# A change to a kernel

A Trainium2 kernel in raw Bass. Each change is traced through the code before it is run; then its result is given, and at the end why.

## The inputs

From the reference program:

~~~python
kernel_name = 'mk_prb_d2_jaxref_r8_7fa0b8'
~~~

The reference program's inputs, by name, type and shape:

~~~text
L0_attn_x: float32 [8, 512, 128]
L0_attn_Wk: float32 [128, 128]
L0_attn_Wq: float32 [128, 128]
L0_attn_Wv: float32 [128, 128]
L0_attn_Wo: float32 [128, 128]
L0_attn_bo: float32 [128]
L0_attn_kln_w: float32 [8]
L0_attn_kln_b: float32 [8]
L0_attn_qln_w: float32 [8]
L0_attn_qln_b: float32 [8]
L0_ffn_norm_gamma: float32 [128]
L0_ffn_slot_norm_gamma: float32 [128]
L0_ffn_slot_embeds: float32 [8, 64, 128]
L0_ffn_w1: float32 [8, 128, 512]
L0_ffn_b1: float32 [8, 512]
L0_ffn_w2: float32 [8, 512, 128]
L0_ffn_b2: float32 [8, 128]
L1_attn_w_q12: float32 [128, 256]
L1_attn_w_k12: float32 [128, 256]
L1_attn_w_v: float32 [128, 128]
L1_attn_lambda_q1: float32 [128]
L1_attn_lambda_k1: float32 [128]
L1_attn_lambda_q2: float32 [128]
L1_attn_lambda_k2: float32 [128]
L1_ffn_ln1_weight: float32 [128]
L1_ffn_ln1_bias: float32 [128]
L1_ffn_ln2_weight: float32 [128]
L1_ffn_ln2_bias: float32 [128]
L1_ffn_qkv_weight: float32 [256, 128]
L1_ffn_proj_weight: float32 [128, 128]
L1_ffn_router_weight: float32 [128, 8]
L1_ffn_moe_w1: float32 [8, 128, 512]
L1_ffn_moe_w2: float32 [8, 512, 128]
~~~

## The kernel

This version passes the check below. Parts that the changes do not touch are left out, as marked.

~~~python
from contextlib import ExitStack
import concourse.bass as bass
from concourse import mybir
ALU = mybir.AluOpType
ACT = mybir.ActivationFunctionType
F32 = mybir.dt.float32
F32R = mybir.dt.float32r
BF16 = mybir.dt.bfloat16
X = mybir.AxisListType.X
P = 128
B, T, D = 8, 512, 128
NT = T // P
TILES = B * NT
H, HD = 16, 8
ES, EXP, SLOTS = 512, 8, 64
HID = 512
NJ = HID // P
EPS = 1e-5
NEG = -1.0e30
KV, S1 = 8, 8
CAP = 1280
class Chain:
    def __init__(self, eng, sem):
        self.eng, self.sem, self.start, self.n, self.it, self.per = eng, sem, 0, 0, 0, 0
    def loop(self, it, per):
        self.start, self.n, self.it, self.per = self.start + self.n, 0, it, per
    def end_loop(self, times):
        assert self.n == self.per, (self.n, self.per)
        self.start, self.n, self.it, self.per = self.start + times * self.per, 0, 0, 0
    def link(self, ins):
        self.n += 1
        ins.then_inc(self.sem, 1)
        self.eng.wait_ge(self.sem, self.it * self.per + (self.start + self.n))
def at(half, par, per, n):
    return half * (2 * per) + (par * per + n)
G = 4
NG = H // G
SL = 32
def units(g):
    for i in range(10):
        if g < NG and i < 8:
            yield "q", g, i
        if 1 <= g <= NG and i >= 2:
            yield "k", g - 1, i - 2
def rings():
    order = [u for g in range(NG + 1) for u in units(g)]
    last = [order[-1 - (len(order) - 1 - r) % 3] for r in range(3)]
    place = {}
    for n, u in enumerate(order):
        before = order[n - 3] if n >= 3 else last[n]
        place[u] = (n % 3, before, n < 3)
    return place
RING = rings()
LAMBDA_INIT = 0.8
DSCALE = float(D) ** -0.25
DMISC = ["Y", "L", "P0", "P1", "P2", "P3", "V", "G0", "G1", "T0", "T1", "T2", "T3", "O"]
NDM = len(DMISC)
DBEFORE = {name: n + 1 for n, name in enumerate(DMISC)}
DBEFORE.update({name: DMISC.index(name) + 2 for name in ("Y", "T0", "T1", "T2", "T3")})
SEEN = ((0, 3, 4, 7), (1, 2, 5, 6))
def build(nc, x_in, wqkv_in, wo_in, bo_in, qlnw_in, qlnb_in, klnw_in, klnb_in, gam_in, sgam_in, slots_in,
# ... lines 62 to 64 left out
    with ctx:
        def sb(name, shape, dt=F32, at=None):
            return (at or ctx).enter_context(nc.sbuf_tensor(name, shape, dt))
        def sem(name):
            return ctx.enter_context(nc.semaphore(name))
        pair01 = [ctx.enter_context(nc.psum_tensor(f"banks{i}", [P, 2, 512], F32)) for i in range(4)]
        bank = [pair01[i // 2][:, i % 2, :] for i in range(8)]
        banks2 = [pair01[i][:] for i in range(3)]
        x = sb("x", [P, TILES, D])
        ident = sb("ident", [P, P])
# ... lines 75 to 78 left out
        wo = sb("wo", [P, D])
# ... lines 80 to 85 left out
        dve_own, act_own, pool_own = sem("dve_own"), sem("act_own"), sem("pool_own")
# ... lines 87 to 108 left out
        identb = Bm("identb", [P, P], BF16)
        mask_q, mask_k = Bm("mask_q", [P, P], BF16), Bm("mask_k", [P, P], BF16)
# ... lines 111 to 113 left out
        qs, ks = Bm("qs", [P, 2, NT, H * SL], F32R), Bm("ks", [P, 2, NT, H * SL], F32R)
        vp = Bm("vp", [P, 2, NT, H * SL])
        kt_ = Bm("kt", [P, 2, T], F32R)
        kp = Bm("kp", [P, NG, G, T], F32R)
        qt1, qt2 = Bm("qt1", [P, 2, T], F32R), Bm("qt2", [P, 2, T], F32R)
        mneg = Bm("mneg", [P, 2, NT, G])
        pt = Bm("pt", [P, 2, G, T])
        ot = Bm("ot", [P, 2, T])
        orc = Bm("orc", [P, NT, G])
        atok = Bm("atok", [P, NT, D])
        aT = Bm("aT", [P, T])
        B_in, B_const = sem("B_ln_in"), sem("B_constants")
        B_qk, B_bo = sem("B_qk_split"), sem("B_bo_added")
        B_mf, B_me = sem("B_misc_full"), sem("B_misc_empty")
        B_kp = [sem(f"B_kp{i}") for i in range(NG)]
        B_s1, B_mx, B_m = sem("B_scores_q"), sem("B_max"), sem("B_max_in_q")
        B_s2, B_ex = sem("B_scores_k"), sem("B_exp")
        B_pv, B_ot = sem("B_pv"), sem("B_o_in_sbuf")
        B_done = sem("B_batch_done")
        MISC = ["K0", "Q0", "K1", "Q1"]
        for g_ in range(1, 6):
            MISC += [f"Z{g_ - 1}"] if g_ <= 4 else []
            MISC += [f"O{g_ - 2}"] if g_ >= 2 else []
            MISC += [f"K{g_ + 1}", f"Q{g_ + 1}"] if g_ <= 2 else []
        MISC += ["A", "W"]
        NM = len(MISC)
        memB.close()
        memC = ctx.enter_context(ExitStack())
        C = lambda name, shape, dt=F32: sb("C_" + name, shape, dt, at=memC)
# ... lines 143 to 180 left out
        comb_dram = nc.dram_tensor("comb_dram", (B, P, 4 * T), F32, kind="Internal").ap()
# ... lines 182 to 198 left out
        qk = D1("qk", [P, 4, T])
# ... lines 200 to 254 left out
        def _(sp):
# ... lines 256 to 267 left out
            def expert_weights(pr, par):
                sp.dma_start(w1[:, par, :], w1_in[bass.ds(pr * (2 * P) + par * P, P), :]).then_inc(C_w[par], 16)
                sp.dma_start(w2[:, par, :, :], w2_in[bass.ds(pr * (2 * HID) + par * HID, HID), :].rearrange(
                    "(j p) d -> p j d", p=P)).then_inc(C_w[par], 16)
# ... lines 272 to 294 left out
            with sp.Fori(0, B) as b:
                for g in range(NG):
                    sp.wait_ge(B_me, b * NM + (MISC.index(f"K{g}") + 2))
                    for r in range(G):
                        rows = slice(SL * r, SL * r + SL)
                        sp.dma_start(kp[rows, g, r, :].bitcast(F32), kt_[rows, g % 2, :].bitcast(F32)).then_inc(B_kp[g], 16)
            sp.wait_ge(B_me, NM * B + 1)
            sp.wait_ge(B_done, B + 2)
            for dst, src in ((ln1w, ln1w_in), (ln1b, ln1b_in), (ln2w, ln2w_in), (ln2b, ln2b_in)):
                sp.dma_start(dst[:], src.partition_broadcast(P)).then_inc(D_in, 16)
            sp.dma_start(wproj[:], wproj_in).then_inc(D_in, 16)
            sp.dma_start(wr[:], wr_in).then_inc(D_in, 16)
# ... lines 307 to 324 left out
        def _(pool):
# ... lines 326 to 343 left out
            own.link(g.memset(vp[:].rearrange("p a t (h s) -> p (a t h) s", s=SL)[:, :, HD:HD + 1], 1.0))
            g.memset(kp[:].bitcast(F32), 0.0).then_inc(B_const, 1)
            pool.wait_ge(B_in, 16 * 4)
            for n in range(2):
                own.link(g.tensor_scalar(lnw[:, n * H:(n + 1) * H, :], ln8[:, n:n + 1, :].broadcast_to([P, H, HD]),
                                         float(HD) ** -0.5 if n == 0 else 1.0, 0.0, ALU.mult, ALU.add))
                own.link(g.tensor_scalar(lnb[:, n * H:(n + 1) * H, :], ln8[:, 2 + n:3 + n, :].broadcast_to([P, H, HD]),
                                         float(HD) ** -0.5 if n == 0 else 1.0, 0.0, ALU.mult, ALU.add))
            pool.wait_ge(B_const, 1)
            pool.sem_inc(B_done, 2)
            with pool.Fori(0, B // 2) as hb:
                own.loop(hb, 2 * NT * 3)
                for par in range(2):
                    pool.wait_ge(B_done, at(hb, par, 1, 1))
                    for t in range(NT):
# ... lines 359 to 375 left out
                        g.tensor_tensor(k_[:, :, HD:2 * HD], qn[:, H:2 * H, :], k_[:, :, 0:HD].bitcast(F32),
                                        ALU.subtract).then_inc(B_qk, 1)
                    xb = x[:, bass.ds(hb * (2 * NT) + par * NT, NT), :]
                    g.tensor_tensor(xb, xb, bo[:].unsqueeze(1).broadcast_to([P, NT, D]), ALU.add).then_inc(B_bo, 1)
            own.end_loop(B // 2)
            pool.wait_ge(D_sd, 1)
            own.link(g.memset(sc[:], NEG))
            pool.wait_ge(D_me, NDM * B + 2)
            pool.sem_inc(D_pv, 8)
            pool.sem_inc(D_sr, 4)
# ... lines 386 to 388 left out
                    def at4(n):
                        return at(j, par, 4, n)
# ... lines 391 to 436 left out
        def _(dve):
# ... lines 438 to 505 left out
                    def dve_max(u):
                        dve.wait_ge(C_lg, at(hb, par, 8, u + 1))
                        v.tensor_reduce(nmax[:, u % 4:u % 4 + 1], bank[2 + u % 4][:], X, ALU.max, negate=True
                                        ).then_inc(C_mx, 1)
                    def scale(u):
                        dve.wait_ge(C_ex, at(hb, par, 8, u + 1) + 4)
                        own.link(v.reciprocal(ersum[:, u % 4:u % 4 + 1], esum[:, u % 4:u % 4 + 1]))
                        v.tensor_scalar(ec[:, u % 4, :], ec[:, u % 4, :], ersum[:, u % 4:u % 4 + 1], None, ALU.mult
                                        ).then_inc(C_sc, 1)
# ... lines 515 to 534 left out
            with dve.Fori(0, EXP // 2) as pr:
                for par in range(2):
# ... lines 537 to 539 left out
                    v.tensor_scalar(pair[:, :, par * SLOTS:(par + 1) * SLOTS],
                                    bank[4 + par][:].rearrange("p (b s) -> p b s", b=B),
                                    b2[:, bass.ds(pr * 2 + par, 1)], None, ALU.add).then_inc(C_es, 1)
            dve.wait_ge(C_crs, 1)
            with dve.Fori(0, B // 2) as hb:
# ... lines 545 to 551 left out
            with dve.Fori(0, B // 2) as hb:
                own.loop(hb, 2 * NG * 3)
                for par in range(2):
                    def dve_max_q(g, i):
                        qt, hp = divmod(i, 2)
                        dve.wait_ge(B_s1, at(hb, par, 8 * NG, 8 * g + i + 1))
                        ring = RING["q", g, i][0]
                        src = banks2[ring][:, :, 0:(qt + 1) * P]
                        ins = v.tensor_reduce(mneg[:, g % 2, qt, 2 * hp:2 * hp + 2], src, X, ALU.max, negate=True)
                        ins.then_inc(B_mx, 1)
                    def dve_m_rows(g):
                        dve.wait_ge(B_mx, at(hb, par, 8 * NG, 8 * g + 8))
                        rows = qs[:, par, :, :].rearrange("p t (h s) -> p t h s", s=SL)[:, :, G * g:G * g + G, :]
                        own.link(v.tensor_copy(rows[:, :, :, 3 * HD], mneg[:, g % 2, :, :]))
                        v.tensor_tensor(rows[:, :, :, 3 * HD + 1], mneg[:, g % 2, :, :],
                                        rows[:, :, :, 3 * HD].bitcast(F32), ALU.subtract).then_inc(B_m, 1)
                    def normalise(g):
                        dve.wait_ge(B_mf, at(hb, par, NM, MISC.index(f"O{g}") + 1))
                        o = bank[6][:].rearrange("p (t h s) -> p t h s", t=NT, h=G)
                        own.link(v.reciprocal(orc[:], o[:, :, :, HD]))
                        if g == 0:
                            dve.wait_ge(B_mf, at(hb, par, NM, 0) + 1)
                        own.link(v.tensor_tensor(
                            atok[:, :, g * G * HD:(g + 1) * G * HD].rearrange("p t (h c) -> p t h c", c=HD),
                            o[:, :, :, 0:HD], orc[:].unsqueeze(3).broadcast_to([P, NT, G, HD]), ALU.mult))
                        dve.sem_inc(B_me, 1)
                    for g in range(NG + 2):
                        for i in range(8):
                            if g < NG:
                                dve_max_q(g, i)
                            if i == 3 and g >= 2:
                                normalise(g - 2)
                        if g < NG:
                            dve_m_rows(g)
                    dve.wait_ge(B_mf, at(hb, par, NM, NM))
                    dve.wait_ge(B_bo, at(hb, par, 1, 1))
                    xb = x[:, bass.ds(hb * (2 * NT) + par * NT, NT), :].rearrange("p t d -> p (t d)")
                    v.tensor_tensor(xb, bank[6][:], xb, ALU.add).then_inc(B_me, 1)
            own.end_loop(B // 2)
            dve.wait_ge(B_me, NM * B + 1)
# ... lines 592 to 629 left out
                    def dve_max2(u):
                        dve.wait_ge(D_sf, at(hb, par, 8, u + 1))
                        v.tensor_reduce(dmx[:, u % 4:u % 4 + 1], bank[2 + u % 4][:], X, ALU.max).then_inc(D_mx, 1)
# ... lines 633 to 644 left out
                    def turned_d(t):
                        dve.wait_ge(D_mf, at(hb, par, NDM, DMISC.index(f"T{t}") + 1))
                        v.tensor_copy(dfT[:, t % 2, :], bank[6][:]).then_inc(D_me, 1)
# ... lines 648 to 751 left out
            def wide(small):
                return small[:].unsqueeze(2).broadcast_to([P, TILES, EXP])
# ... lines 754 to 794 left out
        def _(act):
# ... lines 796 to 825 left out
                    def turned(k):
                        act.wait_ge(C_tp, at(hb, par, 9, k + 1) + 9)
                        src = bank[(9 * par + k) % 2][:]
                        if k == 0:
                            a.copy(xgT[:, par, :], src).then_inc(C_ta, 1)
                        else:
                            if k == 1:
                                act.wait_ge(C_cw[par], hb * 16 + 16)
                            a.copy(comb[:, par, :, (k - 1) * P:k * P],
                                   src.rearrange("p (m n) -> p m n", m=4)).then_inc(C_ta, 1)
                    def expo(u):
                        act.wait_ge(C_mx, at(hb, par, 8, u + 1))
                        act.wait_ge(C_tp, at(hb, par, 9, u + 6) if u < 4 else at(hb, par, 9, u - 2) + 9)
                        i = hb * (2 * NT) + (par * NT + u)
                        acc = csum[:, bass.ds(i, 1)] if u < 4 else esum[:, u % 4:u % 4 + 1]
                        a.activation(ec[:, u % 4, :], bank[2 + u % 4][:], ACT.Exp, bias=nmax[:, u % 4:u % 4 + 1],
                                     accum_out=acc).then_inc(C_ex, 1)
# ... lines 843 to 867 left out
            act.sem_inc(B_pv, 2)
            for g in range(NG):
                act.sem_inc(B_kp[g], 64)
            with act.Fori(0, B // 2) as hb:
                for par in range(2):
                    def misc(name):
                        act.wait_ge(B_mf, at(hb, par, NM, MISC.index(name) + 1))
                    def turned_k(g):
                        misc(f"K{g}")
                        act.wait_ge(B_kp[(g + 2) % NG], at(hb, par, 64, 64 if g < 2 else 128))
                        a.copy(kt_[:, g % 2, :], bank[6][:]).then_inc(B_me, 1)
                    def expo(g, i):
                        kt, hp = divmod(i, 2)
                        act.wait_ge(B_s2, at(hb, par, 8 * NG, 8 * g + i + 1))
                        act.wait_ge(B_pv, at(hb, par, NT * NG, NT * g + kt + 1))
                        w = T - kt * P
                        a.activation(pt[:, kt % 2, 2 * hp:2 * hp + 2, 0:w], banks2[RING["k", g, i][0]][:, :, 0:w],
                                     ACT.Exp).then_inc(B_ex, 1)
                    def turned_q(name, dst):
                        misc(name)
                        a.copy(dst, bank[6][:]).then_inc(B_me, 1)
                    def out_T(g):
                        act.wait_ge(B_pv, at(hb, par, NT * NG, NT * g + NT) + 2)
                        a.copy(ot[:, g % 2, :], bank[7][:]).then_inc(B_ot, 1)
                    for g in range(2):
                        turned_k(g)
                        turned_q(f"Q{g}", qt1[:, g % 2, :])
                    for g in range(NG + 2):
                        for i in range(10):
                            if i == 2 and 1 <= g <= NG:
                                turned_q(f"Z{g - 1}", qt2[:, (g - 1) % 2, :])
                            if i >= 2 and 1 <= g <= NG:
                                expo(g - 1, i - 2)
                            if i == 2 and g >= 2:
                                out_T(g - 2)
                            if i == 5 and 1 <= g <= 2:
                                turned_k(g + 1)
                                turned_q(f"Q{g + 1}", qt1[:, (g + 1) % 2, :])
                    turned_q("A", aT[:])
# ... lines 907 to 910 left out
            act.wait_ge(D_lam, 1)
            a.activation(lms[:, 2:4], lms[:, 0:2], ACT.Exp).then_inc(D_le, 1)
            act.sem_inc(D_df, 4)
            with act.Fori(0, B // 2) as hb:
                own.loop(hb, 2 * 8)
                for par in range(2):
                    def out_of(name, dst, src):
                        act.wait_ge(D_mf, at(hb, par, NDM, DMISC.index(name) + 1))
                        a.copy(dst, src).then_inc(D_me, 1)
# ... lines 920 to 967 left out
        def _(pe):
# ... lines 969 to 1071 left out
            pe.sem_inc(B_ex, 8 * NG)
            pe.sem_inc(B_me, 1)
            pe.sem_inc(B_ot, 1)
            pe.wait_ge(B_const, 1)
            with pe.Fori(0, B // 2) as hb:
                for par in range(2):
                    def misc(name, blocks, turn=True):
                        pe.wait_ge(B_me, at(hb, par, NM, MISC.index(name) + 1))
                        for n, blk in enumerate(blocks):
                            ins = t_.transpose(bank[6][:, n * P:(n + 1) * P], blk, ident[:])
                        ins.then_inc(B_mf, 1)
                    def token_blocks(src, g):
                        return [src[:, par, t, g * P:(g + 1) * P].bitcast(F32) for t in range(NT)]
                    def free_ring(unit):
                        ring, (kind, g, i), across = RING[unit]
                        n = 8 * g + i + 1
                        if across:
                            assert kind == "k"
                            pe.wait_ge(B_ex, at(hb, par, 8 * NG, n))
                        elif kind == "k":
                            pe.wait_ge(B_ex, at(hb, par, 8 * NG, n) + 8 * NG)
                        else:
                            pe.wait_ge(B_mx, at(hb, par, 8 * NG, n))
                        return ring
                    def scores_q(g, i):
                        qt, hp = divmod(i, 2)
                        ring = free_ring(("q", g, i))
                        if i == 0:
                            pe.wait_ge(B_me, at(hb, par, NM, MISC.index(f"Q{g}") + 1) + 1)
                            pe.wait_ge(B_kp[g], at(hb, par, 64, 64) + 64)
                        for h in range(2):
                            dst = banks2[ring][:, h, 0:(qt + 1) * P]
                            t_.matmul(dst, qt1[:, g % 2, qt * P:(qt + 1) * P], kp[:, g, 2 * hp + h, 0:(qt + 1) * P],
                                      start=True, stop=False)
                            ins = t_.matmul(banks2[ring][:, h, qt * P:(qt + 1) * P], identb[:], mask_q[:],
                                            start=False, stop=True)
                        ins.then_inc(B_s1, 1)
                    def scores_k(g, i):
                        kt, hp = divmod(i, 2)
                        ring = free_ring(("k", g, i))
                        if i == 0:
                            pe.wait_ge(B_me, at(hb, par, NM, MISC.index(f"Z{g}") + 1) + 1)
                        for h in range(2):
                            dst = banks2[ring][:, h, 0:T - kt * P]
                            t_.matmul(dst, kp[:, g, 2 * hp + h, kt * P:(kt + 1) * P], qt2[:, g % 2, kt * P:T],
                                      start=True, stop=False)
                            ins = t_.matmul(banks2[ring][:, h, 0:P], identb[:], mask_k[:], start=False, stop=True)
                        ins.then_inc(B_s2, 1)
                    def weigh_values(g, kt):
                        pe.wait_ge(B_ex, at(hb, par, 8 * NG, 8 * g + 2 * kt + 2) + 8 * NG)
                        if kt == 0:
                            pe.wait_ge(B_ot, at(hb, par, NG, g + 1))
                        for r in range(G):
                            h = G * g + r
                            ins = t_.matmul(bank[7][SL * r:SL * r + SL, kt * P:T], vp[:, par, kt, SL * h:SL * h + SL],
                                            pt[:, kt % 2, r, 0:T - kt * P], start=(kt == 0), stop=(kt == NT - 1))
                        ins.then_inc(B_pv, 1)
                    pe.wait_ge(B_qk, at(hb, par, NT, NT))
                    for g in range(2):
                        misc(f"K{g}", token_blocks(ks, g))
                        misc(f"Q{g}", token_blocks(qs, g))
                    for g in range(NG + 2):
                        for i in range(10):
                            if g < NG and i < 8:
                                scores_q(g, i)
                            if i == 1 and 1 <= g <= NG:
                                pe.wait_ge(B_m, at(hb, par, NG, g))
                                misc(f"Z{g - 1}", token_blocks(qs, g - 1))
                            if i >= 2 and 1 <= g <= NG:
                                scores_k(g - 1, i - 2)
                            if i == 2 and g >= 2:
                                weigh_values(g - 2, NT - 1)
                            if i == 4 and g >= 2:
                                pe.wait_ge(B_ot, at(hb, par, NG, g - 1) + 1)
                                misc(f"O{g - 2}", [ot[:, g % 2, t * P:(t + 1) * P] for t in range(NT)])
                            if i == 5 and 1 <= g <= 2:
                                misc(f"K{g + 1}", token_blocks(ks, g + 1))
                                misc(f"Q{g + 1}", token_blocks(qs, g + 1))
                            if i in (5, 7, 9) and 1 <= g <= NG:
                                weigh_values(g - 1, (i - 5) // 2)
                    misc("A", [atok[:, t, :] for t in range(NT)])
                    pe.wait_ge(B_me, at(hb, par, NM, NM) )
                    for t in range(NT):
                        ins = t_.matmul(bank[6][:, t * P:(t + 1) * P], aT[:, t * P:(t + 1) * P], wo[:],
                                        start=True, stop=True)
                    ins.then_inc(B_mf, 1)
                    pe.sem_inc(B_done, 1)
            pe.wait_ge(B_me, NM * B + 1)
# ... lines 1160 to 1162 left out
            with pe.Fori(0, B // 2) as hb:
                for par in range(2):
                    def misc(name, work):
                        n = DMISC.index(name)
                        pe.wait_ge(D_me, at(hb, par, NDM, DBEFORE[name]))
                        work().then_inc(D_mf, 1)
                    def turn(bk, blocks):
                        for n, blk in enumerate(blocks):
                            ins = t_.transpose(bank[bk][:, n * P:(n + 1) * P], blk, ident[:])
                        return ins
# ... lines 1173 to 1192 left out
                    def difference(t):
                        pe.wait_ge(D_df, at(hb, par, NT, t + 1) + 4)
                        misc(f"T{t}", lambda: turn(6, [pr_[:, 2 * (t % 2), m * P:(m + 1) * P] for m in range(NT)]))
# ... lines 1196 to 1304 left out
def kernel(**inputs):
# ... lines 1306 to 1310 left out
    args = {k: nc.dram_tensor(k, v.shape, mybir.dt.from_np(v.dtype), kind="ExternalInput").ap()
            for k, v in arrays.items()}
    out = nc.dram_tensor("out", (B * T, D), F32, kind="ExternalOutput").ap()
# ... lines 1314 to 1317 left out
~~~

## The check

Each version is built for the chip and then run in the instruction-level simulator with its race detector on. The run must end, and the outputs must be finite and agree with the reference within bounds. A version can fail by a data race, a semaphore race, a deadlock, NaN or inf, wrong values, a read of memory that it has not written, or a refusal by the build. The simulator fills memory that was never written with NaN and refuses most reads of bytes that still belong to an earlier tile.

## Change 1, to the kernel above

~~~diff
--- before.py
+++ after.py
@@ -36,21 +36,69 @@
 G = 4
 NG = H // G
 SL = 32
-def units(g):
-    for i in range(10):
-        if g < NG and i < 8:
-            yield "q", g, i
-        if 1 <= g <= NG and i >= 2:
-            yield "k", g - 1, i - 2
-def rings():
-    order = [u for g in range(NG + 1) for u in units(g)]
-    last = [order[-1 - (len(order) - 1 - r) % 3] for r in range(3)]
-    place = {}
-    for n, u in enumerate(order):
-        before = order[n - 3] if n >= 3 else last[n]
-        place[u] = (n % 3, before, n < 3)
-    return place
-RING = rings()
+AHEAD = 12.5
+PG = 2 * NG
+def item_times():
+    for g in range(PG):
+        for i in range(8):
+            yield 8 * g + i, ("q", g, i)
+            yield 8 * g + i + 11.3, ("k", g, i)
+        for kt in range(NT):
+            yield 8 * g + 2 * kt + 14.5, ("pv", g, kt)
+        yield 8 * g - 11.2, ("K", g, 0)
+        yield 8 * g - 4.8, ("Q", g, 0)
+        yield 8 * g + 9.6, ("Z", g, 0)
+        yield 8 * g + 22.4, ("O", g, 0)
+        if g % NG == NG - 1:
+            yield 8 * g + 21.5, ("D", g, 0)
+            yield 8 * g + 24.0, ("A", g, 0)
+            yield 8 * g + 28.0, ("W", g, 0)
+def round_order():
+    items, early = [], set()
+    for time, item in item_times():
+        if time < AHEAD:
+            time += 8 * PG
+            early.add(item)
+        items.append((time, item))
+    return [item for _, item in sorted(items)], early
+ORDER, EARLY = round_order()
+STREAMS = {
+    "q": [x for x in ORDER if x[0] == "q"], "k": [x for x in ORDER if x[0] == "k"],
+    "pv": [x for x in ORDER if x[0] == "pv"], "ot": [x for x in ORDER if x[0] == "pv" and x[2] == NT - 1],
+    "rows": [x for x in ORDER if x[0] == "q" and x[2] == 7],
+    "misc": [x for x in ORDER if x[0] in "KQZOAW"],
+    **{f"K{g}": [x for x in ORDER if x[0] == "K" and x[1] % NG == g] for g in range(NG)},
+}
+def passed(stream, it, ahead, kind, g, i):
+    item = (kind, g % PG, i)
+    names = STREAMS[stream]
+    back = ahead + g // PG - (item in EARLY)
+    return it * len(names) + ((2 + back) * len(names) + names.index(item) + 1)
+UNITS = [x for x in ORDER if x[0] in "qk"]
+def pair_of_banks(unit):
+    return UNITS.index(unit) % 3
+def place_before(names, item, step, first):
+    n = names.index(item)
+    if first:
+        earlier = [x for x in names[n % step:n:step] if x in EARLY]
+        return (earlier[-1], False) if earlier else (None, False)
+    if n >= step:
+        return names[n - step], False
+    return names[-1 - (len(names) - 1 - n) % step], True
+class Skip:
+    def __init__(self, eng, sem, stream, times=1):
+        self.eng, self.sem, self.names, self.times = eng, sem, STREAMS[stream], times
+        self.past(-len(self.names))
+    def past(self, given):
+        n = given
+        while n < len(self.names) and (n < 0 or self.names[n] not in EARLY):
+            n += 1
+        if n > given:
+            if given > 0:
+                self.eng.wait_ge(self.sem, self.times * (len(self.names) + given))
+            self.eng.sem_inc(self.sem, self.times * (n - given))
+    def after(self, item):
+        self.past(self.names.index(item) + 1)
 LAMBDA_INIT = 0.8
 DSCALE = float(D) ** -0.25
 DMISC = ["Y", "L", "P0", "P1", "P2", "P3", "V", "G0", "G1", "T0", "T1", "T2", "T3", "O"]
@@ -130,13 +178,7 @@
         B_s2, B_ex = sem("B_scores_k"), sem("B_exp")
         B_pv, B_ot = sem("B_pv"), sem("B_o_in_sbuf")
         B_done = sem("B_batch_done")
-        MISC = ["K0", "Q0", "K1", "Q1"]
-        for g_ in range(1, 6):
-            MISC += [f"Z{g_ - 1}"] if g_ <= 4 else []
-            MISC += [f"O{g_ - 2}"] if g_ >= 2 else []
-            MISC += [f"K{g_ + 1}", f"Q{g_ + 1}"] if g_ <= 2 else []
-        MISC += ["A", "W"]
-        NM = len(MISC)
+        B_end = sem("B_over")
         memB.close()
         memC = ctx.enter_context(ExitStack())
         C = lambda name, shape, dt=F32: sb("C_" + name, shape, dt, at=memC)
@@ -292,14 +334,26 @@
             for n, w in enumerate((qlnw_in, klnw_in, qlnb_in, klnb_in)):
                 sp.dma_start(ln8[:, n, :], w.partition_broadcast(P)).then_inc(B_in, 16)
             sp.wait_ge(B_const, 1)
-            with sp.Fori(0, B) as b:
-                for g in range(NG):
-                    sp.wait_ge(B_me, b * NM + (MISC.index(f"K{g}") + 2))
+            def spread_keys(it, first):
+                skips = [Skip(sp, B_kp[g], f"K{g}", 64) for g in range(NG)] if first else None
+                for item in STREAMS["misc"]:
+                    kind, g, _ = item
+                    if kind != "K" or (first and item not in EARLY):
+                        continue
+                    sp.wait_ge(B_me, passed("misc", it, item in EARLY, kind, g, 0))
                     for r in range(G):
                         rows = slice(SL * r, SL * r + SL)
-                        sp.dma_start(kp[rows, g, r, :].bitcast(F32), kt_[rows, g % 2, :].bitcast(F32)).then_inc(B_kp[g], 16)
-            sp.wait_ge(B_me, NM * B + 1)
-            sp.wait_ge(B_done, B + 2)
+                        sp.dma_start(kp[rows, g % NG, r, :].bitcast(F32), kt_[rows, g % 2, :].bitcast(F32)
+                                     ).then_inc(B_kp[g % NG], 16)
+                    if first:
+                        skips[g % NG].after(item)
+            spread_keys(-1, True)
+            with sp.Fori(0, B // 2) as it:
+                spread_keys(it, False)
+            for g in range(NG):
+                sp.wait_ge(B_kp[g], 64 * 2 * (B // 2 + 2))
+            sp.sem_inc(B_end, 1)
+            sp.wait_ge(B_end, 5)
             for dst, src in ((ln1w, ln1w_in), (ln1b, ln1b_in), (ln2w, ln2w_in), (ln2b, ln2b_in)):
                 sp.dma_start(dst[:], src.partition_broadcast(P)).then_inc(D_in, 16)
             sp.dma_start(wproj[:], wproj_in).then_inc(D_in, 16)
@@ -378,6 +432,10 @@
                     xb = x[:, bass.ds(hb * (2 * NT) + par * NT, NT), :]
                     g.tensor_tensor(xb, xb, bo[:].unsqueeze(1).broadcast_to([P, NT, D]), ALU.add).then_inc(B_bo, 1)
             own.end_loop(B // 2)
+            pool.wait_ge(B_done, B + 2)
+            pool.sem_inc(B_qk, 2 * NT)
+            pool.sem_inc(B_end, 1)
+            pool.wait_ge(B_end, 5)
             pool.wait_ge(D_sd, 1)
             own.link(g.memset(sc[:], NEG))
             pool.wait_ge(D_me, NDM * B + 2)
@@ -549,46 +607,60 @@
                         dve.wait_ge(C_op, at(hb, par, NT, t + 1) + 2 * NT)
                         v.scalar_tensor_tensor(out=xi, in0=bank[t][:, 0:D], scalar=crs[:, bass.ds(i, 1)], in1=xi,
                                                op0=ALU.mult, op1=ALU.add).then_inc(C_os, 1)
-            with dve.Fori(0, B // 2) as hb:
-                own.loop(hb, 2 * NG * 3)
-                for par in range(2):
-                    def dve_max_q(g, i):
-                        qt, hp = divmod(i, 2)
-                        dve.wait_ge(B_s1, at(hb, par, 8 * NG, 8 * g + i + 1))
-                        ring = RING["q", g, i][0]
-                        src = banks2[ring][:, :, 0:(qt + 1) * P]
-                        ins = v.tensor_reduce(mneg[:, g % 2, qt, 2 * hp:2 * hp + 2], src, X, ALU.max, negate=True)
-                        ins.then_inc(B_mx, 1)
-                    def dve_m_rows(g):
-                        dve.wait_ge(B_mx, at(hb, par, 8 * NG, 8 * g + 8))
-                        rows = qs[:, par, :, :].rearrange("p t (h s) -> p t h s", s=SL)[:, :, G * g:G * g + G, :]
-                        own.link(v.tensor_copy(rows[:, :, :, 3 * HD], mneg[:, g % 2, :, :]))
-                        v.tensor_tensor(rows[:, :, :, 3 * HD + 1], mneg[:, g % 2, :, :],
-                                        rows[:, :, :, 3 * HD].bitcast(F32), ALU.subtract).then_inc(B_m, 1)
-                    def normalise(g):
-                        dve.wait_ge(B_mf, at(hb, par, NM, MISC.index(f"O{g}") + 1))
-                        o = bank[6][:].rearrange("p (t h s) -> p t h s", t=NT, h=G)
-                        own.link(v.reciprocal(orc[:], o[:, :, :, HD]))
-                        if g == 0:
-                            dve.wait_ge(B_mf, at(hb, par, NM, 0) + 1)
-                        own.link(v.tensor_tensor(
-                            atok[:, :, g * G * HD:(g + 1) * G * HD].rearrange("p t (h c) -> p t h c", c=HD),
-                            o[:, :, :, 0:HD], orc[:].unsqueeze(3).broadcast_to([P, NT, G, HD]), ALU.mult))
-                        dve.sem_inc(B_me, 1)
-                    for g in range(NG + 2):
-                        for i in range(8):
-                            if g < NG:
-                                dve_max_q(g, i)
-                            if i == 3 and g >= 2:
-                                normalise(g - 2)
-                        if g < NG:
-                            dve_m_rows(g)
-                    dve.wait_ge(B_mf, at(hb, par, NM, NM))
-                    dve.wait_ge(B_bo, at(hb, par, 1, 1))
-                    xb = x[:, bass.ds(hb * (2 * NT) + par * NT, NT), :].rearrange("p t d -> p (t d)")
+            def dve_round(it, first):
+                skips = {"q": Skip(dve, B_mx, "q"), "rows": Skip(dve, B_m, "rows")} if first else None
+                def max_q(item):
+                    _, g, i = item
+                    qt, hp = divmod(i, 2)
+                    dve.wait_ge(B_s1, passed("q", it, item in EARLY, "q", g, i))
+                    v.tensor_reduce(mneg[:, g % 2, qt, 2 * hp:2 * hp + 2], banks2[pair_of_banks(item)][:, :, 0:(qt + 1) * P],
+                                    X, ALU.max, negate=True).then_inc(B_mx, 1)
+                def max_rows(item):
+                    _, g, i = item
+                    dve.wait_ge(B_mx, passed("q", it, item in EARLY, "q", g, i))
+                    rows = qs[:, g // NG, :, :].rearrange("p t (h s) -> p t h s", s=SL)[:, :, G * (g % NG):G * (g % NG) + G, :]
+                    own.link(v.tensor_copy(rows[:, :, :, 3 * HD], mneg[:, g % 2, :, :]))
+                    v.tensor_tensor(rows[:, :, :, 3 * HD + 1], mneg[:, g % 2, :, :],
+                                    rows[:, :, :, 3 * HD].bitcast(F32), ALU.subtract).then_inc(B_m, 1)
+                def normalise(g):
+                    dve.wait_ge(B_mf, passed("misc", it, False, "O", g, 0))
+                    o = bank[6][:].rearrange("p (t h s) -> p t h s", t=NT, h=G)
+                    own.link(v.reciprocal(orc[:], o[:, :, :, HD]))
+                    if g % NG == 0:
+                        dve.wait_ge(B_mf, passed("misc", it, False, "A", g - 1, 0))
+                    c0 = (g % NG) * G * HD
+                    own.link(v.tensor_tensor(
+                        atok[:, :, c0:c0 + G * HD].rearrange("p t (h c) -> p t h c", c=HD),
+                        o[:, :, :, 0:HD], orc[:].unsqueeze(3).broadcast_to([P, NT, G, HD]), ALU.mult))
+                    dve.sem_inc(B_me, 1)
+                def residual(g):
+                    dve.wait_ge(B_mf, passed("misc", it, False, "W", g, 0))
+                    dve.wait_ge(B_bo, at(it, g // NG, 1, 1))
+                    xb = x[:, bass.ds(it * (2 * NT) + (g // NG) * NT, NT), :].rearrange("p t d -> p (t d)")
                     v.tensor_tensor(xb, bank[6][:], xb, ALU.add).then_inc(B_me, 1)
+                for item in ORDER:
+                    kind, g, i = item
+                    if first and item not in EARLY:
+                        continue
+                    if kind == "q":
+                        max_q(item)
+                        if first:
+                            skips["q"].after(item)
+                        if i == 7:
+                            max_rows(item)
+                            if first:
+                                skips["rows"].after(item)
+                    elif kind == "O":
+                        normalise(g)
+                    elif kind == "W":
+                        residual(g)
+            dve_round(-1, True)
+            with dve.Fori(0, B // 2) as it:
+                own.loop(it, PG * 3)
+                dve_round(it, False)
             own.end_loop(B // 2)
-            dve.wait_ge(B_me, NM * B + 1)
+            dve.sem_inc(B_end, 1)
+            dve.wait_ge(B_end, 5)
             for c in range(4):
                 for i in range(8):
                     ins = v.bn_stats(bn6[:, i, :], x[:, 8 * c + i, :])
@@ -865,45 +937,48 @@
                     act.wait_ge(C_pp, pr * 2 + (q + 1) + 2)
                     a.copy(eo[:, 4 * q:4 * q + 4, bass.ds(pr, 1), :].squeeze(2),
                            bank[6 + q][:].rearrange("p (b d) -> p b d", b=4)).then_inc(C_ps, 1)
-            act.sem_inc(B_pv, 2)
-            for g in range(NG):
-                act.sem_inc(B_kp[g], 64)
-            with act.Fori(0, B // 2) as hb:
-                for par in range(2):
-                    def misc(name):
-                        act.wait_ge(B_mf, at(hb, par, NM, MISC.index(name) + 1))
-                    def turned_k(g):
-                        misc(f"K{g}")
-                        act.wait_ge(B_kp[(g + 2) % NG], at(hb, par, 64, 64 if g < 2 else 128))
-                        a.copy(kt_[:, g % 2, :], bank[6][:]).then_inc(B_me, 1)
-                    def expo(g, i):
-                        kt, hp = divmod(i, 2)
-                        act.wait_ge(B_s2, at(hb, par, 8 * NG, 8 * g + i + 1))
-                        act.wait_ge(B_pv, at(hb, par, NT * NG, NT * g + kt + 1))
-                        w = T - kt * P
-                        a.activation(pt[:, kt % 2, 2 * hp:2 * hp + 2, 0:w], banks2[RING["k", g, i][0]][:, :, 0:w],
-                                     ACT.Exp).then_inc(B_ex, 1)
-                    def turned_q(name, dst):
-                        misc(name)
-                        a.copy(dst, bank[6][:]).then_inc(B_me, 1)
-                    def out_T(g):
-                        act.wait_ge(B_pv, at(hb, par, NT * NG, NT * g + NT) + 2)
-                        a.copy(ot[:, g % 2, :], bank[7][:]).then_inc(B_ot, 1)
-                    for g in range(2):
-                        turned_k(g)
-                        turned_q(f"Q{g}", qt1[:, g % 2, :])
-                    for g in range(NG + 2):
-                        for i in range(10):
-                            if i == 2 and 1 <= g <= NG:
-                                turned_q(f"Z{g - 1}", qt2[:, (g - 1) % 2, :])
-                            if i >= 2 and 1 <= g <= NG:
-                                expo(g - 1, i - 2)
-                            if i == 2 and g >= 2:
-                                out_T(g - 2)
-                            if i == 5 and 1 <= g <= 2:
-                                turned_k(g + 1)
-                                turned_q(f"Q{g + 1}", qt1[:, (g + 1) % 2, :])
-                    turned_q("A", aT[:])
+            def act_round(it, first):
+                skips = {n: Skip(act, s_, n) for n, s_ in (("k", B_ex), ("ot", B_ot), ("misc", B_me))} if first else None
+                def turned(item, dst):
+                    kind, g, _ = item
+                    act.wait_ge(B_mf, passed("misc", it, item in EARLY, kind, g, 0))
+                    if kind == "K":
+                        act.wait_ge(B_kp[(g - 2) % NG], 64 * passed(f"K{(g - 2) % NG}", it, item in EARLY, "K", g - 2, 0))
+                    a.copy(dst, bank[6][:]).then_inc(B_me, 1)
+                def expo(item):
+                    _, g, i = item
+                    kt, hp = divmod(i, 2)
+                    act.wait_ge(B_s2, passed("k", it, item in EARLY, "k", g, i))
+                    g2, kt2 = (g, kt - 2) if kt >= 2 else (g - 1, kt + 2)
+                    act.wait_ge(B_pv, passed("pv", it, item in EARLY, "pv", g2, kt2))
+                    w = T - kt * P
+                    a.activation(pt[:, kt % 2, 2 * hp:2 * hp + 2, 0:w], banks2[pair_of_banks(item)][:, :, 0:w],
+                                 ACT.Exp).then_inc(B_ex, 1)
+                def out_T(item):
+                    _, g, kt = item
+                    act.wait_ge(B_pv, passed("pv", it, item in EARLY, "pv", g, kt))
+                    a.copy(ot[:, g % 2, :], bank[7][:]).then_inc(B_ot, 1)
+                for item in ORDER:
+                    kind, g, i = item
+                    if first and item not in EARLY:
+                        continue
+                    if kind == "k":
+                        expo(item)
+                        if first:
+                            skips["k"].after(item)
+                    elif kind == "pv" and i == NT - 1:
+                        out_T(item)
+                        if first:
+                            skips["ot"].after(item)
+                    elif kind in ("K", "Q", "Z", "A"):
+                        turned(item, {"K": kt_[:, g % 2, :], "Q": qt1[:, g % 2, :], "Z": qt2[:, g % 2, :], "A": aT[:]}[kind])
+                        if first:
+                            skips["misc"].after(item)
+            act_round(-1, True)
+            with act.Fori(0, B // 2) as it:
+                act_round(it, False)
+            act.sem_inc(B_end, 1)
+            act.wait_ge(B_end, 5)
             act.wait_ge(D_var, 1)
             a.activation(sd[:], sd[:], ACT.Sqrt, bias=eps[:, 0:1]).then_inc(D_sd, 1)
             act.wait_ge(D_var, 2)
@@ -1069,94 +1144,101 @@
                                             eo[:, bass.ds(hb * 2 + par, 1), m, :].squeeze(1), start=(m == 0),
                                             stop=(m == 3))
                         ins.then_inc(C_op, 1)
-            pe.sem_inc(B_ex, 8 * NG)
-            pe.sem_inc(B_me, 1)
-            pe.sem_inc(B_ot, 1)
+            def pe_round(it, first):
+                skips = {n: Skip(pe, s_, n) for n, s_ in (("q", B_s1), ("k", B_s2), ("pv", B_pv), ("misc", B_mf))
+                         } if first else None
+                def free_banks(item):
+                    before, earlier = place_before(UNITS, item, 3, first)
+                    if before:
+                        names = STREAMS[before[0]]
+                        pe.wait_ge(B_mx if before[0] == "q" else B_ex,
+                                   it * len(names) + ((1 if earlier else 2) * len(names) + names.index(before) + 1))
+                    return pair_of_banks(item)
+                def scores_q(item):
+                    _, g, i = item
+                    qt, hp = divmod(i, 2)
+                    ring = free_banks(item)
+                    if i == 0:
+                        pe.wait_ge(B_me, passed("misc", it, item in EARLY, "Q", g, 0))
+                        pe.wait_ge(B_kp[g % NG], 64 * passed(f"K{g % NG}", it, item in EARLY, "K", g, 0))
+                    for h in range(2):
+                        dst = banks2[ring][:, h, 0:(qt + 1) * P]
+                        t_.matmul(dst, qt1[:, g % 2, qt * P:(qt + 1) * P], kp[:, g % NG, 2 * hp + h, 0:(qt + 1) * P],
+                                  start=True, stop=False)
+                        ins = t_.matmul(banks2[ring][:, h, qt * P:(qt + 1) * P], identb[:], mask_q[:],
+                                        start=False, stop=True)
+                    ins.then_inc(B_s1, 1)
+                def scores_k(item):
+                    _, g, i = item
+                    kt, hp = divmod(i, 2)
+                    ring = free_banks(item)
+                    if i == 0:
+                        pe.wait_ge(B_me, passed("misc", it, item in EARLY, "Z", g, 0))
+                    for h in range(2):
+                        dst = banks2[ring][:, h, 0:T - kt * P]
+                        t_.matmul(dst, kp[:, g % NG, 2 * hp + h, kt * P:(kt + 1) * P], qt2[:, g % 2, kt * P:T],
+                                  start=True, stop=False)
+                        ins = t_.matmul(banks2[ring][:, h, 0:P], identb[:], mask_k[:], start=False, stop=True)
+                    ins.then_inc(B_s2, 1)
+                def weigh_values(item):
+                    _, g, kt = item
+                    pe.wait_ge(B_ex, passed("k", it, item in EARLY, "k", g, 2 * kt + 1))
+                    if kt == 0:
+                        pe.wait_ge(B_ot, passed("ot", it, item in EARLY, "pv", g - 1, NT - 1))
+                    for r in range(G):
+                        h = G * (g % NG) + r
+                        ins = t_.matmul(bank[7][SL * r:SL * r + SL, kt * P:T],
+                                        vp[:, g // NG, kt, SL * h:SL * h + SL],
+                                        pt[:, kt % 2, r, 0:T - kt * P], start=(kt == 0), stop=(kt == NT - 1))
+                    ins.then_inc(B_pv, 1)
+                def through_bank_6(item):
+                    kind, g, _ = item
+                    names = STREAMS["misc"]
+                    before, earlier = place_before(names, item, 1, first)
+                    if before:
+                        pe.wait_ge(B_me, it * len(names) + ((1 if earlier else 2) * len(names) + names.index(before) + 1))
+                    c0 = (g % NG) * P
+                    if kind == "K":
+                        if g % NG == 0:
+                            pe.wait_ge(B_qk, it * (2 * NT) + (2 * (item in EARLY) + g // NG + 1) * NT)
+                        blocks = [ks[:, g // NG, t, c0:c0 + P].bitcast(F32) for t in range(NT)]
+                    elif kind in "QZ":
+                        if kind == "Z":
+                            pe.wait_ge(B_m, passed("rows", it, item in EARLY, "q", g, 7))
+                        blocks = [qs[:, g // NG, t, c0:c0 + P].bitcast(F32) for t in range(NT)]
+                    elif kind == "O":
+                        pe.wait_ge(B_ot, passed("ot", it, item in EARLY, "pv", g, NT - 1))
+                        blocks = [ot[:, g % 2, t * P:(t + 1) * P] for t in range(NT)]
+                    elif kind == "A":
+                        blocks = [atok[:, t, :] for t in range(NT)]
+                    for t in range(NT):
+                        dst = bank[6][:, t * P:(t + 1) * P]
+                        if kind == "W":
+                            ins = t_.matmul(dst, aT[:, t * P:(t + 1) * P], wo[:], start=True, stop=True)
+                        else:
+                            ins = t_.transpose(dst, blocks[t], ident[:])
+                    ins.then_inc(B_mf, 1)
+                for item in ORDER:
+                    kind, g, i = item
+                    if first and item not in EARLY:
+                        continue
+                    if kind == "q":
+                        scores_q(item)
+                    elif kind == "k":
+                        scores_k(item)
+                    elif kind == "pv":
+                        weigh_values(item)
+                    elif kind == "D":
+                        pe.sem_inc(B_done, 1)
+                    else:
+                        through_bank_6(item)
+                    if first and kind != "D":
+                        skips["misc" if kind in "KQZOAW" else kind].after(item)
             pe.wait_ge(B_const, 1)
-            with pe.Fori(0, B // 2) as hb:
-                for par in range(2):
-                    def misc(name, blocks, turn=True):
-                        pe.wait_ge(B_me, at(hb, par, NM, MISC.index(name) + 1))
-                        for n, blk in enumerate(blocks):
-                            ins = t_.transpose(bank[6][:, n * P:(n + 1) * P], blk, ident[:])
-                        ins.then_inc(B_mf, 1)
-                    def token_blocks(src, g):
-                        return [src[:, par, t, g * P:(g + 1) * P].bitcast(F32) for t in range(NT)]
-                    def free_ring(unit):
-                        ring, (kind, g, i), across = RING[unit]
-                        n = 8 * g + i + 1
-                        if across:
-                            assert kind == "k"
-                            pe.wait_ge(B_ex, at(hb, par, 8 * NG, n))
-                        elif kind == "k":
-                            pe.wait_ge(B_ex, at(hb, par, 8 * NG, n) + 8 * NG)
-                        else:
-                            pe.wait_ge(B_mx, at(hb, par, 8 * NG, n))
-                        return ring
-                    def scores_q(g, i):
-                        qt, hp = divmod(i, 2)
-                        ring = free_ring(("q", g, i))
-                        if i == 0:
-                            pe.wait_ge(B_me, at(hb, par, NM, MISC.index(f"Q{g}") + 1) + 1)
-                            pe.wait_ge(B_kp[g], at(hb, par, 64, 64) + 64)
-                        for h in range(2):
-                            dst = banks2[ring][:, h, 0:(qt + 1) * P]
-                            t_.matmul(dst, qt1[:, g % 2, qt * P:(qt + 1) * P], kp[:, g, 2 * hp + h, 0:(qt + 1) * P],
-                                      start=True, stop=False)
-                            ins = t_.matmul(banks2[ring][:, h, qt * P:(qt + 1) * P], identb[:], mask_q[:],
-                                            start=False, stop=True)
-                        ins.then_inc(B_s1, 1)
-                    def scores_k(g, i):
-                        kt, hp = divmod(i, 2)
-                        ring = free_ring(("k", g, i))
-                        if i == 0:
-                            pe.wait_ge(B_me, at(hb, par, NM, MISC.index(f"Z{g}") + 1) + 1)
-                        for h in range(2):
-                            dst = banks2[ring][:, h, 0:T - kt * P]
-                            t_.matmul(dst, kp[:, g, 2 * hp + h, kt * P:(kt + 1) * P], qt2[:, g % 2, kt * P:T],
-                                      start=True, stop=False)
-                            ins = t_.matmul(banks2[ring][:, h, 0:P], identb[:], mask_k[:], start=False, stop=True)
-                        ins.then_inc(B_s2, 1)
-                    def weigh_values(g, kt):
-                        pe.wait_ge(B_ex, at(hb, par, 8 * NG, 8 * g + 2 * kt + 2) + 8 * NG)
-                        if kt == 0:
-                            pe.wait_ge(B_ot, at(hb, par, NG, g + 1))
-                        for r in range(G):
-                            h = G * g + r
-                            ins = t_.matmul(bank[7][SL * r:SL * r + SL, kt * P:T], vp[:, par, kt, SL * h:SL * h + SL],
-                                            pt[:, kt % 2, r, 0:T - kt * P], start=(kt == 0), stop=(kt == NT - 1))
-                        ins.then_inc(B_pv, 1)
-                    pe.wait_ge(B_qk, at(hb, par, NT, NT))
-                    for g in range(2):
-                        misc(f"K{g}", token_blocks(ks, g))
-                        misc(f"Q{g}", token_blocks(qs, g))
-                    for g in range(NG + 2):
-                        for i in range(10):
-                            if g < NG and i < 8:
-                                scores_q(g, i)
-                            if i == 1 and 1 <= g <= NG:
-                                pe.wait_ge(B_m, at(hb, par, NG, g))
-                                misc(f"Z{g - 1}", token_blocks(qs, g - 1))
-                            if i >= 2 and 1 <= g <= NG:
-                                scores_k(g - 1, i - 2)
-                            if i == 2 and g >= 2:
-                                weigh_values(g - 2, NT - 1)
-                            if i == 4 and g >= 2:
-                                pe.wait_ge(B_ot, at(hb, par, NG, g - 1) + 1)
-                                misc(f"O{g - 2}", [ot[:, g % 2, t * P:(t + 1) * P] for t in range(NT)])
-                            if i == 5 and 1 <= g <= 2:
-                                misc(f"K{g + 1}", token_blocks(ks, g + 1))
-                                misc(f"Q{g + 1}", token_blocks(qs, g + 1))
-                            if i in (5, 7, 9) and 1 <= g <= NG:
-                                weigh_values(g - 1, (i - 5) // 2)
-                    misc("A", [atok[:, t, :] for t in range(NT)])
-                    pe.wait_ge(B_me, at(hb, par, NM, NM) )
-                    for t in range(NT):
-                        ins = t_.matmul(bank[6][:, t * P:(t + 1) * P], aT[:, t * P:(t + 1) * P], wo[:],
-                                        start=True, stop=True)
-                    ins.then_inc(B_mf, 1)
-                    pe.sem_inc(B_done, 1)
-            pe.wait_ge(B_me, NM * B + 1)
+            pe_round(-1, True)
+            with pe.Fori(0, B // 2) as it:
+                pe_round(it, False)
+            pe.sem_inc(B_end, 1)
             pe.wait_ge(D_in, 16 * 14)
             pe.sem_inc(D_me, 2)
             pe.sem_inc(D_ex, 4)
~~~

### Trace

**1. Inventory, in diff order.**
- Module level: `units`, `rings` and `RING` go. `item_times`, `ORDER`, `EARLY`, `STREAMS`, `passed`, `place_before` and `Skip` come in, with `AHEAD = 12.5` and `PG = 8`.
- Semaphores: the `MISC` list and `NM` go, and `B_end` comes in.
- SP: the `kp` spreading is driven by stream `misc`. It counts on `B_me` and `B_kp[0..3]`, and the end wait becomes `B_end >= 5`.
- Pool: after its batch loop it gains `wait_ge(B_done, B + 2)`, `sem_inc(B_qk, 2 * NT)` and the `B_end` handshake.
- DVE: `dve_round` touches `mneg`, `qs`, `orc`, `atok`, `x`, bank 6, the bank pairs, `B_mx`, `B_m` and `B_me`. The final wait on `B_me` goes.
- ACT: `act_round` touches `kt_`, `qt1`, `qt2`, `aT`, `pt`, `ot`, `B_ex`, `B_ot` and `B_me`.
- PE: `pe_round` touches `B_s1`, `B_s2`, `B_pv`, `B_mf`, `B_done` and `B_qk`. The final `B_me` wait goes.

**2. What is EARLY.** An item is early when its time is under 12.5.
- q: group 0 at 0..7, and group 1 with i 0..4 at 8..12.
- k: (0,0) at 11.3 and (0,1) at 12.3.
- K: groups 0, 1, 2 at -11.2, -3.2, 4.8. K3 is at 12.8, so it is not early.
- Q: groups 0, 1, 2 at -4.8, 3.2, 11.2. Z0 is at 9.6.
- No pv, O, D, A or W item is early.

Early items move by +64, so K0 sorts at 52.8, Q0 at 59.2 and K1 at 60.8. In loop trip `it` they serve round it+1. The prologue call with it = -1 serves round 0.

**3. Do the prologue counts fit?** `Skip` starts with `past(-len)`. For stream q (64 items) it adds 64 for the phantom round, plus the non-early items that precede the first early one.
For q(0,0) with it = -1, `passed` has back = 1+0-1 = 0. That gives -64 + 128 + index + 1 = 65 + index, one more than 64 + index, so the wait is met exactly by that item's own increment. The `given > 0` wait orders each jump after the preceding real increment. The counts agree.

**4. Can increments on B_me from two engines be confused?** ACT signals K, Q, Z and A; DVE signals O and W. PE's `through_bank_6` waits for the preceding misc item (`place_before(names, item, 1, first)`) before it issues the next, so each increment is chained through bank 6. The two signallers stay in one order.

**5. Bank pairs.** There are 128 units, and 128 % 3 = 2, so the ring does not continue evenly across trips. `place_before` picks `names[-1 - (len - 1 - n) % step]` for n < 3. For n = 0, 127 % 3 = 1 gives index 126, and 126 % 3 = 0, the same pair. In the prologue, `names[n % step:n:step]` keeps the last early unit on that pair. This closes.

**6. End of the DVE loop.** The last residual writes `x` tiles 28..31 with `.then_inc(B_me, 1)`, and the removed wait on `B_me` no longer covers it. `dve.sem_inc(B_end, 1)` proves no completion. The first reader of tile 28 is `bn_stats` at c = 3, after 24 others. Whether a wait separates the c trips lies in left-out lines. This is a possible hazard, left open.

**7. Is D a sound release?** D7 sorts at 77.5, directly after pv(7,3) at 76.5. It is a bare `pe.sem_inc(B_done, 1)` with no PE wait between them. The Trainium skill's PSUM page says that an increment on a sequencer instruction is not a completion signal for the preceding matmuls. Pool could then rewrite half 1 of `vp` while pv(7,3) still reads it. The Pool writes in its batch loop are partly left out, so this is a possible race and not a certain one.

**8. Pool's B_qk supply against PE's demand.** PE waits in the K branch when `g % NG == 0`:
`pe.wait_ge(B_qk, it * (2 * NT) + (2 * (item in EARLY) + g // NG + 1) * NT)`.
- Prologue K0: -8 + 3·4 = 4, which is batch 0.
- it = 0: K4 needs 8 (batch 1), and K0 needs 12 (batch 2).
- it = 2: K4 needs 24, and K0 needs 16 + 12 = 28 (batch 6).
- it = 3: K4 needs 32 (batch 7), and K0 needs 24 + 12 = 36, for a ninth batch that does not exist.

Pool gives `.then_inc(B_qk, 1)` once per t. The removed PE line `at(hb, par, NT, NT)` confirms four per batch. The loop therefore supplies 8·4 = 32. The other 8 come from `pool.sem_inc(B_qk, 2 * NT)`, which stands after `pool.wait_ge(B_done, B + 2)`.

**9. Can B_done reach 10 before PE stops at that K0?** Pool itself adds 2. PE adds one at each D, at D3 (45.5) and D7 (77.5), and the prologue skips D.
- After three full trips: 2 + 6 = 8.
- In trip it = 3, D3 at 45.5 makes 9.
- K0 at 52.8 comes next, and PE waits there for `B_qk >= 36`.
- D7 at 77.5, which would make 10, lies behind K0 in PE's own program order.

Pool's last batch needs only `at(3, 1, 1, 1)` = 8, so it finishes and `B_qk` stands at 32. Pool then waits for `B_done >= 10` while it stands at 9. PE waits for 36 while `B_qk` stands at 32. No printed line gives either count from another engine: SP, ACT and DVE never increment `B_qk` or `B_done`, and no `Skip` is built on them. SP's old wait at `B + 2` for the end of all batches confirms that 10 is the total.

**10. Remaining places.** `B_end` takes one increment each from SP, Pool, DVE, ACT and PE, and every wait is for 5, so no mixed count arises. SP's final `B_kp` value is 64·2·6 = 768. The phantom round gives 2, the prologue and its skips give 2, and four trips give 8: 12 units of 64 = 768. K6, K7 and K3 are not early, and their skip runs to the end of the list. This closes.

**11. Weighing.** Step 9 is a cycle between PE and Pool on every schedule: K0 in the last trip waits on Pool, and Pool waits on D7 behind K0. The hazards in steps 6 and 7 are only possible, and step 7 depends on how the increment is modelled. The forecast is that the run stops in the fourth trip of the attention loop with PE held at `B_qk` and Pool at `B_done`.

Verdict before the run: it deadlocks (chance of passing: 4 in 100).

### Result

The version failed with a data race.

~~~text
RaceCondition: Single-core race (core 0)
WRITE(B_vp) without proper synchronization with prior op READ(B_vp) which is PE instruction #1141, but this WRITE is only synchronized with PE instructions through #1136.
Prior Instruction I-6312 :  PE Matmult wait:S[B_exp]>=R[PE_tmp_6291] out=[dt.float32@banks3_set+896:[[1024, 32], [1, 128]]] in=[dt.float32@B_pt_set+2048:[[4096, 128], [1, 128]], dt.float32@B_vp_set+1920:[[4096, 128], [1, 32]]] start_tensor_calc=False stop_tensor_calc=True tile_size=(128, 32) tile_position=(0, 0) 
Current Instruction I-524 :  PL TensorCopy out=[dt.float32@B_vp_set+1536:[[4096, 128], [32, 16], [1, 8]]] in=[dt.float32@qkv_set:R[Pool_tmp_529][[12288, 128], [1, 128]]]  update:S[pool_own]++1
~~~

## Trying a fix

Step 7's missing wait already bites at D3: PE #1141 reads `vp` at +1920, half 0, while Pool's TensorCopy at +1536 is synchronized only through #1136. `B_done` must follow `B_pv`. Steps 9 and 6 need earlier phantom `B_qk` counts and a final DVE `B_me` wait.

~~~diff
--- before.py
+++ after.py
@@ -433,6 +433,7 @@
                     g.tensor_tensor(xb, xb, bo[:].unsqueeze(1).broadcast_to([P, NT, D]), ALU.add).then_inc(B_bo, 1)
             own.end_loop(B // 2)
+            pool.wait_ge(B_qk, B * NT)
+            pool.sem_inc(B_qk, 2 * NT)
             pool.wait_ge(B_done, B + 2)
-            pool.sem_inc(B_qk, 2 * NT)
             pool.sem_inc(B_end, 1)
             pool.wait_ge(B_end, 5)
@@ -660,4 +661,5 @@
                 dve_round(it, False)
             own.end_loop(B // 2)
+            dve.wait_ge(B_me, passed("misc", B // 2 - 1, False, "W", PG - 1, 0))
             dve.sem_inc(B_end, 1)
             dve.wait_ge(B_end, 5)
@@ -1230,4 +1232,5 @@
                         weigh_values(item)
                     elif kind == "D":
+                        pe.wait_ge(B_pv, passed("pv", it, False, "pv", g, NT - 1))
                         pe.sem_inc(B_done, 1)
                     else:
~~~

The D wait counts pv(g,3) itself, so every earlier `vp` read has completed before Pool is released. The eight extra `B_qk` counts now follow all 32 real ones, so K0 can reach 36 before D7. DVE's last wait equals six rounds of `misc`, which W7 completes. No added wait needs a later item of its own engine. The remaining risk is a fault hidden by the first race, in the phantom round or in left-out lines. Chance of passing: 83 in 100.

The patched version passed the check.

The pass confirms the three hunks together; no run tested one alone, and none was on a chip. The fault is cured: PE now waits for `B_pv` before each `B_done` increment. That gives up PE issuing the items behind D while pv(g,3) is unfinished. "Steps 9 and 6 need" is too strong for step 6, whose hazard rests on left-out lines, so the DVE `B_me` wait may be spare order.

## Why change 1 failed

The rule is in the Trainium skill's PSUM page: an increment on a sequencer instruction may fire while an earlier matmul is in flight. Before the change, `sem_inc(B_done, 1)` followed the wait for A's copy, `at(hb, par, NM, NM)`, and matmuls complete in order, so it proved pv done. By that page the moved increment is unsafe on a chip too; whether its timing would corrupt `vp` was not run.

The trace in hindsight. Step 7 had the mechanism but only for D7, and closed with "a possible race and not a certain one". It never tried D3, although step 9 counted D3 and `B_done` starting at 2. D3 in trip 0 is the first release that Pool needs: it brings `B_done` to the 3 that batch 2 waits for. K7 (44.8), q(5,5) (45) and k(4,2) (45.3) stand between pv(3,3) and D3, and none of them waits for pv(3,3). Lack of order does not depend on timing, so step 11 ranked it wrongly below a stop in trip 3.

The cycle of steps 8 and 9 recounts correctly: K0 needs 36, `B_qk` stands at 32, and `B_done` stops at 9 against 10. It is a second fault by the code, but no run showed it, because the race ended the failing run first. The patched version does not have it: `pool.wait_ge(B_qk, B * NT)` waits for Pool's own 32 before 8 are added, and the wait for `B_done` comes after.

Step 6 rightly stayed open, and the runs do not settle it. Its "after 24 others" is a miscount: tile 28 is `8 * c + i` with c = 3 and i = 4, so 28 others come before it.

Step 10 is also wrong in a detail: the skip past K6 does not run to the end of its list, because the early K2 sorts after K6 and SP's DMAs raise its count. The total of 768 stands.

To carry over. When a release increment is moved to a new place in PE's order, check that it rides on the last matmul reading the buffer, on a later matmul or on a drain, or follows a wait proving that last matmul complete. Check the first release the other engine needs, and rank an unordered pair by the trip in which it is met.
